# PSUM pool for the x transposes in the prologue of a two-layer GAT kernel that interleaves edge counting, head-0 projection and Strassen sums

A Trainium2 kernel in Tile, reviewed for correctness before it was run.

## The reference

~~~python
import numpy as np
import jax
import jax.numpy as jnp
def _softmax(x, axis=-1):
    return jax.nn.softmax(x, axis=axis)
def _gelu(x):
    return jax.nn.gelu(x, approximate=True)
def _silu(x):
    return jax.nn.silu(x)
def _sigmoid(x):
    return jax.nn.sigmoid(x)
def _layernorm(x, axis=-1, eps=1e-05):
    m = jnp.mean(x, axis=axis, keepdims=True)
    v = jnp.var(x, axis=axis, keepdims=True)
    return (x - m) / jnp.sqrt(v + eps)
def _scatter_add(tgt, idx, src, axis=0):
    return tgt.at[idx].add(src)
def _segment_sum(src, seg, n):
    return jax.ops.segment_sum(src, seg, n)
kernel_name = 'mk_gnn_resnorm_d1_gnn_r16_0762b3'
def setup_inputs(seed: int=0):
    np.random.seed(seed)
    _w = jnp.asarray
    def _rec_inputs():
        import jax
        import jax.numpy as jnp
        _gk = jax.random.key(seed)
        x = -0.0001538 + 1 * jax.random.normal(jax.random.fold_in(_gk, 1), (512, 768), jnp.float32)
        _s = jax.random.randint(jax.random.fold_in(_gk, 2), (8192,), 0, 512, jnp.int32)
        _d = jax.random.randint(jax.random.fold_in(_gk, 3), (8192,), 0, 512, jnp.int32)
        _loop = jnp.arange(512, dtype=jnp.int32)
        src = jnp.concatenate([_s, _d, _loop])
        dst = jnp.concatenate([_d, _s, _loop])
        _o = jnp.argsort(dst, stable=True)
        src = src[_o]
        dst = dst[_o]
        return (x, src, dst)
    x, src, dst = _rec_inputs()
    def _L0_gnn_setup():
        import jax, jax.numpy as jnp
        import numpy as np
        NEG_SLOPE = 0.2
        EPS = 1e-16
        N_NODES = 512
        N_EDGES = 4096
        D_IN = 768
        D_HID = 768
        H1 = 8
        H2 = 1
        def gat_layer(x, W, a_s, a_d, b, edge_index, concat):
            n = x.shape[0]
            H, C = a_s.shape
            h = (x @ W).reshape(n, H, C)
            src, dst = (edge_index[0], edge_index[1])
            alpha_s = jnp.einsum('nhc,hc->nh', h, a_s)
            alpha_d = jnp.einsum('nhc,hc->nh', h, a_d)
            e = jax.nn.leaky_relu(alpha_s[src] + alpha_d[dst], NEG_SLOPE)
            m = jax.ops.segment_max(e, dst, num_segments=n)
            e = jnp.exp(e - m[dst])
            denom = jax.ops.segment_sum(e, dst, num_segments=n)
            alpha = e / (denom[dst] + EPS)
            msg = h[src] * alpha[:, :, None]
            out = jax.ops.segment_sum(msg, dst, num_segments=n)
            out = out.reshape(n, H * C) if concat else out.mean(axis=1)
            return out + b
        key = jax.random.key(seed)
        ks = jax.random.split(key, 10)
        x = jax.random.normal(ks[0], (N_NODES, D_IN), dtype=jnp.float32)
        edge_list = jax.random.randint(ks[1], (2, N_EDGES), 0, N_NODES, dtype=jnp.int32)
        s = 0.05
        W1 = jax.random.normal(ks[2], (D_IN, H1 * D_HID), dtype=jnp.float32) * s
        a_src1 = jax.random.normal(ks[3], (H1, D_HID), dtype=jnp.float32) * s
        a_dst1 = jax.random.normal(ks[4], (H1, D_HID), dtype=jnp.float32) * s
        b1 = jnp.zeros((H1 * D_HID,), dtype=jnp.float32)
        W2 = jax.random.normal(ks[5], (H1 * D_HID, H2 * D_HID), dtype=jnp.float32) * s
        a_src2 = jax.random.normal(ks[6], (H2, D_HID), dtype=jnp.float32) * s
        a_dst2 = jax.random.normal(ks[7], (H2, D_HID), dtype=jnp.float32) * s
        b2 = jnp.zeros((H2 * D_HID,), dtype=jnp.float32)
        return {'x': x, 'W1': W1, 'a_src1': a_src1, 'a_dst1': a_dst1, 'b1': b1, 'W2': W2, 'a_src2': a_src2, 'a_dst2': a_dst2, 'b2': b2, 'edge_list': edge_list}
    _L0_gnn_all = _L0_gnn_setup()
    _L0_gnn_in = {k: v for k, v in _L0_gnn_all.items() if k in ('W1', 'a_src1', 'a_dst1', 'b1', 'W2', 'a_src2', 'a_dst2', 'b2')}
    del _L0_gnn_all
    return {'x': x, 'src': src, 'dst': dst, 'L0_gnn_W1': _L0_gnn_in['W1'], 'L0_gnn_a_src1': _L0_gnn_in['a_src1'], 'L0_gnn_a_dst1': _L0_gnn_in['a_dst1'], 'L0_gnn_b1': _L0_gnn_in['b1'], 'L0_gnn_W2': _L0_gnn_in['W2'], 'L0_gnn_a_src2': _L0_gnn_in['a_src2'], 'L0_gnn_a_dst2': _L0_gnn_in['a_dst2'], 'L0_gnn_b2': _L0_gnn_in['b2']}
def reference(x, src, dst, L0_gnn_W1, L0_gnn_a_src1, L0_gnn_a_dst1, L0_gnn_b1, L0_gnn_W2, L0_gnn_a_src2, L0_gnn_a_dst2, L0_gnn_b2):
    import jax
    import jax.numpy as jnp
    def _L0_gnn_ref(x, W1, a_src1, a_dst1, b1, W2, a_src2, a_dst2, b2, edge_list):
        import jax, jax.numpy as jnp
        import numpy as np
        NEG_SLOPE = 0.2
        EPS = 1e-16
        N_NODES = 512
        N_EDGES = 4096
        D_IN = 768
        D_HID = 768
        H1 = 8
        H2 = 1
        def gat_layer(x, W, a_s, a_d, b, edge_index, concat):
            n = x.shape[0]
            H, C = a_s.shape
            h = (x @ W).reshape(n, H, C)
            src, dst = (edge_index[0], edge_index[1])
            alpha_s = jnp.einsum('nhc,hc->nh', h, a_s)
            alpha_d = jnp.einsum('nhc,hc->nh', h, a_d)
            e = jax.nn.leaky_relu(alpha_s[src] + alpha_d[dst], NEG_SLOPE)
            m = jax.ops.segment_max(e, dst, num_segments=n)
            e = jnp.exp(e - m[dst])
            denom = jax.ops.segment_sum(e, dst, num_segments=n)
            alpha = e / (denom[dst] + EPS)
            msg = h[src] * alpha[:, :, None]
            out = jax.ops.segment_sum(msg, dst, num_segments=n)
            out = out.reshape(n, H * C) if concat else out.mean(axis=1)
            return out + b
        h = gat_layer(x, W1, a_src1, a_dst1, b1, edge_list, concat=True)
        h = jax.nn.elu(h)
        out = gat_layer(h, W2, a_src2, a_dst2, b2, edge_list, concat=True)
        return out
    edge_index = jnp.stack([src, dst])
    x = _layernorm(x + _L0_gnn_ref(x, L0_gnn_W1, L0_gnn_a_src1, L0_gnn_a_dst1, L0_gnn_b1, L0_gnn_W2, L0_gnn_a_src2, L0_gnn_a_dst2, L0_gnn_b2, edge_index), axis=-1)
    return x
_drawn_inputs = setup_inputs
def setup_inputs(seed=0):
    import zlib
    import numpy as np
    out = dict(_drawn_inputs(seed))
    spreads = {'L0_gnn_b1': (0.0, 0.1), 'L0_gnn_b2': (0.0, 0.1)}
    factors = {}
    for name, (base, spread) in spreads.items():
        noise = np.random.default_rng([zlib.crc32(name.encode()), seed]).standard_normal(out[name].shape)
        drawn = base * np.exp(spread * noise) if base else spread * noise
        out[name] = jnp.asarray(drawn.astype(out[name].dtype))
    for name, factor in factors.items():
        out[name] = (out[name] * factor).astype(out[name].dtype)
    return out
~~~

## The kernel before

This version deadlocked:

~~~text
DeadlockException: Deadlock detected!
Tile tr_596 (needed by I-597, InstMatmult from kernel.py::231) is waiting for a slot of tag 'tr' (without tag= or offset=, a tile's tag is its name) of pool 'tr' (bufs=2); all of that tag's slots are held by tr_257, tr_465.
If the tiles on a line above must be live at the same time, raise bufs= for their tag or give some of them another tag.
  line 542, in kernel: with _tile.TileContext(nc) as tc:
~~~

~~~python
from contextlib import ExitStack
import concourse.bass as bass
import concourse.tile as tile
from concourse import mybir
from concourse._compat import with_exitstack
from concourse.masks import make_identity
F32 = mybir.dt.float32
F16 = mybir.dt.float16
BF16 = mybir.dt.bfloat16
I32 = mybir.dt.int32
AF = mybir.ActivationFunctionType
ALU = mybir.AluOpType
AX = mybir.AxisListType
NEG_SLOPE = 0.2
EPS_DEN = 1e-16
EPS_LN = 1e-5
NO_EDGE = -1e30
@with_exitstack
def kernel_body(
    ctx: ExitStack,
    tc: tile.TileContext,
    x: bass.AP,
    src: bass.AP,
    dst: bass.AP,
    w1: bass.AP,
    a_src1: bass.AP,
    a_dst1: bass.AP,
    b1: bass.AP,
    w2: bass.AP,
    a_src2: bass.AP,
    a_dst2: bass.AP,
    b2: bass.AP,
    out: bass.AP,
):
    nc = tc.nc
    P = 128
    N, D = x.shape
    H = a_src1.shape[0]
    E = src.shape[0]
    NT = N // P
    DC = D // P
    HALF = D // 2
    EC = E // P
    EH = EC // 2
    HK = DC // 2
    HN = N // 2
    L, R = slice(0, HALF), slice(HALF, D)
    assert N == NT * P and NT == 4 and D == DC * P and E == EC * P and EC == 2 * EH and EH <= P
    assert N <= 512 and HALF <= 512 and DC == 2 * HK
    const = ctx.enter_context(tc.tile_pool(name="const", bufs=1))
    keep = ctx.enter_context(tc.tile_pool(name="keep", bufs=1))
    wpool = ctx.enter_context(tc.tile_pool(name="weights", bufs=1))
    hpool = ctx.enter_context(tc.tile_pool(name="hpool", bufs=2))
    small = ctx.enter_context(tc.tile_pool(name="small", bufs=4))
    mm = ctx.enter_context(tc.tile_pool(name="mm", bufs=5, space=bass.MemoryType.PSUM))
    tr = ctx.enter_context(tc.tile_pool(name="tr", bufs=2, space=bass.MemoryType.PSUM))
    bc = ctx.enter_context(tc.tile_pool(name="bc", bufs=1, space=bass.MemoryType.PSUM))
    ctx.enter_context(tc.manual_schedule())
    def row_bcast(ap_row):
        return bass.AP(tensor=ap_row.tensor, offset=ap_row.offset, ap=[[0, P], [1, D]])
    idx_i = const.tile([EH, 2, 2, P], I32, name="idx_i")
    for j, v in enumerate((dst, src)):
        nc.sync.dma_start(idx_i[:, j], v.rearrange("(r c p) -> c r p", p=P, c=EH))
    def load_x():
        t_ = hpool.tile([P, NT, D], F32, name="hs")
        for t in range(NT):
            nc.sync.dma_start(t_[:, t, :], x[t * P:(t + 1) * P, :])
        return t_
    W1, W2, A = {}, {}, {}
    def load_w(W, h, slot, block):
        W[h] = []
        for r in range(2):
            w = wpool.tile([P, HK, D], F32, name=f"{slot}{r}")
            for k in range(HK):
                nc.sync.dma_start(w[:, k, :], block(r * HK + k))
            W[h].append(w)
    def load_w1(h, slot="w1"):
        load_w(W1, h, slot, lambda k: w1[k * P:(k + 1) * P, h * D:(h + 1) * D])
    def load_w2(h):
        load_w(W2, h, "w2", lambda k: w2[h * D + k * P:h * D + (k + 1) * P, :])
    def load_a(h, a_s, a_d):
        A[h] = []
        for name, a in (("a_s", a_s), ("a_d", a_d)):
            v = wpool.tile([P, D], F32, name=name, bufs=2)
            nc.sync.dma_start(v, row_bcast(a))
            A[h].append(v)
    x_sb = hpool.tile([P, NT, D], F32, name="hs")
    W1[0] = [wpool.tile([P, HK, D], F32, name=f"w1{r}") for r in range(2)]
    for tiles, cols in (((2,), L), ((3,), R), ((0, 1), None)):
        for t in tiles:
            nc.scalar.dma_start(x_sb[:, t, :], x[t * P:(t + 1) * P, :])
        if cols is not None:
            for r in range(2):
                nc.sync.dma_start(W1[0][r][:, :, cols],
                                  w1[r * HK * P:(r + 1) * HK * P, cols].rearrange("(k p) d -> p k d", p=P))
    b1_rows = const.tile([H * DC, P], F32, name="b1_rows")
    nc.sync.dma_start(b1_rows, b1.rearrange("(j p) -> j p", p=P))
    load_w1(1, "w2")
    load_a(0, a_src1[0], a_dst1[0])
    load_a(1, a_src1[1], a_dst1[1])
    b2_bc = const.tile([P, D], F32, name="b2_bc")
    nc.sync.dma_start(b2_bc, row_bcast(b2))
    nodes = const.tile([P, N], F16, name="nodes")
    nc.gpsimd.iota(nodes, pattern=[[1, N]], base=0, channel_multiplier=0,
                   allow_small_or_imprecise_dtypes=True)
    ident = const.tile([P, P], F32, name="ident")
    make_identity(nc, ident)
    eps_ln = const.tile([P, 1], F32, name="eps_ln")
    nc.vector.memset(eps_ln, EPS_LN)
    ones = const.tile([P, 1], F32, name="ones")
    nc.vector.memset(ones, 1.0)
    far = const.tile([P, 1], F32, name="far")
    nc.vector.memset(far, -NO_EDGE)
    idx_f = const.tile([EH, 2, 2, P], F32, name="idx_f")
    nc.vector.tensor_copy(idx_f, idx_i)
    idx = const.tile([P, 2, EC], F32, name="idx")
    psi = tr.tile([P, 512], F32, name="tr")
    for j in range(2):
        for r in range(2):
            nc.tensor.transpose(psi[:, (2 * j + r) * EH:(2 * j + r + 1) * EH], idx_f[:, j, r, :],
                                ident[:EH, :EH])
    nc.vector.tensor_copy(idx, psi[:, :2 * EC].rearrange("p (j c) -> p j c", j=2))
    B = 32
    W = 2 * B
    first = [min(max(round(((c + 0.5) * P * N / E) / B - 1), 0), N // B - 2) for c in range(EC)]
    base = const.tile([P, EC], F32, name="base")
    runs = []
    for c in range(EC):
        if not runs or first[c] != first[runs[-1][0]]:
            runs.append([c, c])
        runs[-1][1] = c + 1
    for lo, hi in runs:
        nc.gpsimd.memset(base[:, lo:hi], float(first[lo] * B))
    rel = const.tile([P, EC], F16, name="rel")
    nc.vector.tensor_tensor(rel, idx[:, 0, :], base, op=ALU.subtract)
    below = const.tile([P, EC], F16, name="below")
    nc.vector.tensor_scalar(below, rel, 0.0, None, op0=ALU.is_lt)
    stray = const.tile([P, 1], F32, name="stray")
    nc.vector.scalar_tensor_tensor(below, rel, float(W), below, op0=ALU.is_ge, op1=ALU.add,
                                   accum_out=stray)
    pst = tr.tile([P, 512], F32, name="tr")
    nc.tensor.matmul(pst[:1, :1], stray, ones, start=True, stop=True)
    flag = const.tile([1, 1], I32, name="flag")
    nc.vector.tensor_copy(flag, pst[:1, :1])
    cnt = keep.tile([P, NT, N], F32, name="cnt")
    absent = keep.tile([P, NT, N], BF16, name="absent")
    xT = keep.tile([P, DC, N], F32, name="xT")
    xS = keep.tile([P, 3, HK, HN], F32, name="xS")
    scr = keep.tile([P, D], BF16, name="scr")
    def left(aT, s):
        a11, a12 = aT[:, :HK, :HN], aT[:, HK:, :HN]
        a21, a22 = aT[:, :HK, HN:], aT[:, HK:, HN:]
        tt = nc.vector.tensor_tensor
        return dict(P1=a11, P2=a12, P3=s[:, 2], P4=a22, P5=s[:, 0], P6=s[:, 1], P7=a21), [
            lambda: tt(s[:, 0], a21, a22, op=ALU.add),
            lambda: tt(s[:, 1], s[:, 0], a11, op=ALU.subtract),
            lambda: tt(a21, a11, a21, op=ALU.subtract),
            lambda: tt(s[:, 2], a12, s[:, 1], op=ALU.subtract),
        ]
    def right(W_, slot):
        lo, hi = W_
        b11, b12, b21, b22 = lo[:, :, L], lo[:, :, R], hi[:, :, L], hi[:, :, R]
        t1, t2, t4 = (wpool.tile([P, HK, HALF], F32, name=f"{slot}t{j}") for j in (1, 2, 4))
        tt = nc.vector.tensor_tensor
        return dict(P1=b11, P2=b21, P3=b22, P4=t4, P5=t1, P6=t2, P7=b12), [
            lambda: tt(t1, b12, b11, op=ALU.subtract),
            lambda: tt(t2, b22, t1, op=ALU.subtract),
            lambda: tt(b12, b22, b12, op=ALU.subtract),
            lambda: tt(t4, b21, t2, op=ALU.subtract),
        ]
    def product(ps, A_, B_, p, i, start):
        for k in range(HK):
            nc.tensor.matmul(ps[:, :HALF], A_[p][:, k, i * P:(i + 1) * P], B_[p][:, k, :],
                             start=start and k == 0, stop=k == HK - 1, skip_group_check=True)
    HS, AL, BC = {}, {}, {}
    def new_alpha(h):
        AL[h] = (small.tile([P, NT], F32, name="al_s"), small.tile([P, NT], F32, name="al_d"))
    def logits(h, feats, t):
        for al, a, sign in zip(AL[h], A[h], (1.0, -1.0)):
            nc.vector.scalar_tensor_tensor(scr, feats[:, t, :], sign, a, op0=ALU.mult,
                                           op1=ALU.mult, accum_out=al[:, t:t + 1])
    def projection(h, XA, B_):
        HS[h] = hs = hpool.tile([P, NT, D], F32, name="hs")
        new_alpha(h)
        bank = {}
        add = nc.vector.tensor_tensor
        def pair(p, i, start, empty):
            def multiply():
                if start:
                    bank[i] = mm.tile([P, 512], F32, name="mm")
                product(bank[i], XA, B_, p, i, start)
            return multiply, lambda: empty(i, bank[i][:, :HALF])
        steps = [
            ("P1", True, lambda i, ps: nc.scalar.copy(hs[:, 2 + i, L], ps)),
            ("P2", False, lambda i, ps: nc.scalar.copy(hs[:, i, L], ps)),
            ("P6", True, lambda i, ps: add(hs[:, i, R], hs[:, 2 + i, L], ps, op=ALU.add)),
            ("P7", True, lambda i, ps: add(hs[:, 2 + i, R], hs[:, i, R], ps, op=ALU.add)),
            ("P4", False, lambda i, ps: add(hs[:, 2 + i, L], hs[:, i, R], ps, op=ALU.add)),
            ("P5", True, lambda i, ps: add(hs[:, 2 + i, R], hs[:, 2 + i, R], ps, op=ALU.add)),
            ("P3", False, lambda i, ps: add(hs[:, i, R], hs[:, i, R], ps, op=ALU.add)),
        ]
        return [pair(p, i, start, empty) for p, start, empty in steps for i in range(2)]
    def second(h, A_, B_):
        bank = {}
        def pair(p, i, start, acc, new):
            def multiply():
                if start:
                    bank[i] = mm.tile([P, 512], F32, name="mm")
                product(bank[i], A_, B_, p, i, start)
            def empty():
                a, ps = acc(i), bank[i][:, :HALF]
                if new and h == 0:
                    nc.vector.tensor_copy(a, ps)
                else:
                    nc.vector.tensor_tensor(a, a, ps, op=ALU.add)
            return multiply, empty
        steps = [
            ("P1", True, lambda i: u2[:, i, :], True),
            ("P2", False, lambda i: h2[:, i, L], True),
            ("P6", True, lambda i: u2[:, i, :], False),
            ("P7", True, lambda i: h2[:, 2 + i, R], True),
            ("P4", False, lambda i: h2[:, 2 + i, L], True),
            ("P5", True, lambda i: h2[:, 2 + i, R], False),
            ("P3", False, lambda i: h2[:, i, R], True),
        ]
        return [pair(p, i, *rest) for p, *rest in steps for i in range(2)]
    def turn_x(t):
        for ks in (range(4), range(4, DC)):
            ps = tr.tile([P, 512], F32, name="tr")
            for j, k in enumerate(ks):
                nc.tensor.transpose(ps[:, j * P:(j + 1) * P], x_sb[:, t, k * P:(k + 1) * P], ident)
            nc.scalar.copy(xT[:, ks.start:ks.stop, t * P:(t + 1) * P],
                           ps[:, :len(ks) * P].rearrange("p (k n) -> p k n", n=P))
    b1T = const.tile([P, H * DC], F32, name="b1T")
    nb1T = const.tile([P, H * DC], F32, name="nb1T")
    def counted(t, ps):
        nc.scalar.copy(cnt[:, t, :], ps[:, :N])
        nc.scalar.activation(absent[:, t, :], ps[:, :N], AF.Relu, bias=far, scale=NO_EDGE)
    def whole_projection(h):
        HS[h] = hs = hpool.tile([P, NT, D], F32, name="hs")
        new_alpha(h)
        bank = {}
        def step(t, cols, r):
            def multiply():
                if r == 0:
                    bank[t, cols.start] = mm.tile([P, 512], F32, name="mm")
                ps = bank[t, cols.start][:, :HALF]
                for k in range(HK):
                    nc.tensor.matmul(ps, xT[:, r * HK + k, t * P:(t + 1) * P], W1[h][r][:, k, cols],
                                     start=r == 0 and k == 0, stop=r == 1 and k == HK - 1)
                if r == 1:
                    nc.scalar.copy(hs[:, t, cols], ps)
            return multiply
        groups = ((2, L), (3, L), (2, R), (3, R), (0, L), (0, R), (1, L), (1, R))
        return [step(t, cols, r) for t, cols in groups for r in range(2)]
    with tc.tile_pool(name="onehot", bufs=4) as ohp:
        order = []
        for g in range(NT):
            rs = [list(range(lo, hi)) for lo, hi in runs if lo * NT // EC == g]
            while any(rs):
                order.append([r.pop(0) for r in rs if r])
        hits = {}
        for c in range(EC):
            for k in range(2):
                hits[first[c] + k] = hits.get(first[c] + k, 0) + 1
        todo = dict(hits)
        cps, done = {}, 0
        od = ohp.tile([P, EC, W], BF16, name="odw", bufs=1)
        def destinations(lo, hi):
            hi = min(hi, EC)
            nc.vector.tensor_tensor(od[:, lo:hi, :],
                                    rel[:, lo:hi].unsqueeze(2).to_broadcast([P, hi - lo, W]),
                                    nodes[:, :W].unsqueeze(1).to_broadcast([P, hi - lo, W]),
                                    op=ALU.is_equal)
        def sources(wave):
            hot = {}
            for c in wave:
                hot[c] = ohp.tile([P, N], BF16, name="os", bufs=36)
                nc.vector.tensor_scalar(hot[c], nodes, idx[:, 1, c:c + 1], None, op0=ALU.is_equal)
            return hot
        def count(wave, hot):
            nonlocal done
            for k in range(2):
                for c in wave:
                    b = first[c] + k
                    t, r = b * B // P, b * B % P
                    if t not in cps:
                        cps[t] = tr.tile([P, 512], F32, name="tr")
                    nc.tensor.matmul(cps[t][r:r + B, :N], od[:, c, k * B:(k + 1) * B], hot[c],
                                     start=todo[b] == hits[b], stop=todo[b] == 1,
                                     tile_position=(0, r), skip_group_check=True)
                    todo[b] -= 1
            while done < NT and all(todo[b] == 0 for b in range(done * P // B, (done + 1) * P // B)):
                counted(done, cps[done])
                done += 1
        XA, xsums = left(xT, xS)
        B1, tsums = right(W1[1], "w2")
        items = whole_projection(0)
        turns = {0: 2, 2: 3, 8: 0, 12: 1}
        wholes = len(items)
        extra = {2: xsums[:2], 3: tsums[:2], 4: [*tsums[2:], lambda: logits(0, HS[0], 2)],
                 5: [lambda: logits(0, HS[0], 3)], 6: [*xsums[2:], lambda: logits(0, HS[0], 0)]}
        BW = 4
        batches = [order[i:i + BW] for i in range(0, len(order), BW)]
        pos, ready, quarter = 0, 0, EC // NT
        for n, batch in enumerate(batches):
            while ready <= max(c for wave in batch for c in wave):
                destinations(ready, ready + quarter)
                ready += quarter
            hot = [sources(wave) for wave in batch]
            for f in extra.pop(n, []):
                f()
            want = min(2 + ((n + 1) * (wholes + 4) * BW + len(order) - 1) // len(order), wholes + 4)
            while pos < want:
                if pos == wholes:
                    pairs = projection(1, XA, B1)
                    items += [lambda p=p: (p[0](), p[1]()) for p in pairs[:4]]
                if pos in turns:
                    turn_x(turns[pos])
                items[pos]()
                pos += 1
            if n == 2:
                psb = mm.tile([P, 512], F32, name="mm")
                nc.tensor.transpose(psb[:, :H * DC], b1_rows, ident[:H * DC, :H * DC])
                nc.scalar.copy(b1T, psb[:, :H * DC])
                nc.scalar.activation(nb1T, psb[:, :H * DC], AF.Copy, scale=-1.0)
            if n == 1:
                again = nc.values_load(flag[:1, :1], min_val=0, max_val=E)
            for wave, h_ in zip(batch, hot):
                count(wave, h_)
        assert not extra and pos == len(items) and done == NT
        logits(0, HS[0], 1)
        with tc.If(again != 0):
            for t in range(NT):
                ps = mm.tile([P, 512], F32, name="mm")
                for c in range(EC):
                    o1 = ohp.tile([P, P], BF16, name="od")
                    o2 = ohp.tile([P, N], BF16, name="os", bufs=36)
                    nc.vector.tensor_scalar(o1, nodes[:, t * P:(t + 1) * P], idx[:, 0, c:c + 1], None,
                                            op0=ALU.is_equal)
                    nc.vector.tensor_scalar(o2, nodes, idx[:, 1, c:c + 1], None, op0=ALU.is_equal)
                    nc.tensor.matmul(ps[:, :N], o1, o2, start=c == 0, stop=c == EC - 1)
                counted(t, ps)
    late = ctx.enter_context(tc.tile_pool(name="late", bufs=1))
    h2 = late.tile([P, NT, D], F32, name="h2")
    u2 = late.tile([P, 2, HALF], F32, name="u2")
    gT = late.tile([P, DC, N], F32, name="gT")
    gS = late.tile([P, 3, HK, HN], F32, name="gS")
    PT = late.tile([P, NT, N], F32, name="PT")
    work = ctx.enter_context(tc.tile_pool(name="work", bufs=2))
    def spread(h):
        BC[h] = bc.tile([P, 512], F32, name="bc")
        for t in range(NT):
            nc.tensor.transpose(BC[h][:, t * P:(t + 1) * P],
                                AL[h][0][:, t:t + 1].to_broadcast([P, P]), ident)
    def scores(h, t):
        return rank(lift(h, t), t)
    def lift(h, t):
        q = work.tile([P, N], F32, name="q", bufs=4)
        nc.scalar.activation(q, BC[h][:, :N], AF.Identity, bias=AL[h][1][:, t:t + 1], scale=-1.0)
        return q
    def rank(q, t):
        nc.vector.scalar_tensor_tensor(q, q, NEG_SLOPE, q, op0=ALU.mult, op1=ALU.min)
        nmax = small.tile([P, 1], F32, name="nmax")
        nc.vector.tensor_tensor_reduce(out=q, in0=q, in1=absent[:, t, :], scale=1.0, scalar=-NO_EDGE,
                                       op0=ALU.add, op1=ALU.min, accum_out=nmax)
        nc.scalar.activation(q, q, AF.Exp, bias=nmax, scale=-1.0)
        return q
    def weigh(q, t, scale=True):
        den = small.tile([P, 1], F32, name="den")
        nc.vector.scalar_tensor_tensor(q, q, 1.0, cnt[:, t, :], op0=ALU.mult, op1=ALU.mult,
                                       accum_out=den)
        rden = small.tile([P, 1], F32, name="rden")
        nc.vector.tensor_scalar(rden, den, EPS_DEN, None, op0=ALU.add)
        nc.vector.reciprocal(rden, rden)
        if scale:
            nc.vector.tensor_scalar(q, q, rden, None, op0=ALU.mult)
        return rden
    def turn(q, t):
        ps = tr.tile([P, 512], F32, name="tr")
        for s in range(NT):
            nc.tensor.transpose(ps[:, s * P:(s + 1) * P], q[:, s * P:(s + 1) * P], ident)
        nc.scalar.copy(PT[:, :, t * P:(t + 1) * P], ps[:, :N].rearrange("p (s d) -> p s d", d=P))
    def aggregate(h, c):
        ps = mm.tile([P, 512], F32, name="mm")
        for s in range(NT):
            nc.tensor.matmul(ps[:, :N], HS[h][:, s, c * P:(c + 1) * P], PT[:, s, :],
                             start=(s == 0), stop=(s == NT - 1))
        j = h * DC + c
        neg = work.tile([P, N], F32, name="neg")
        pos = work.tile([P, N], F32, name="pos")
        nc.scalar.activation(neg, ps[:, :N], AF.Relu, bias=nb1T[:, j:j + 1], scale=-1.0)
        nc.scalar.activation(pos, ps[:, :N], AF.Relu, bias=b1T[:, j:j + 1])
        nc.scalar.activation(neg, neg, AF.Exp, scale=-1.0)
        return lambda: nc.vector.scalar_tensor_tensor(gT[:, c, :], neg, -1.0, pos, op0=ALU.add, op1=ALU.add)
    pairs[4][0]()
    spread(0)
    q = [lift(0, t) for t in range(NT)]
    for n in range(5, 14):
        pairs[n][0]()
        if n == 5:
            for t in range(NT):
                rank(q[t], t)
        elif n < 10:
            weigh(q[n - 6], n - 6)
        pairs[n - 1][1]()
        if n in (7, 9, 10, 11):
            t = (n - 7) // 2 if n < 10 else n - 8
            turn(q[t], t)
        if n > 11:
            logits(1, HS[1], n - 10)
    pairs[13][1]()
    load_w2(0)
    B2, pending = right(W2[0], "w2")
    for h in range(H):
        last = h == H - 1
        if h + 2 < H:
            load_w1(h + 2)
            load_a(h + 2, a_src1[h + 2], a_dst1[h + 2])
        elif h + 2 == H:
            load_a(H, a_src2[0], a_dst2[0])
            new_alpha(H)
        else:
            xr = load_x()
        GA, gsums = left(gT, gS)
        finish = []
        for c in range(DC):
            finish.append(aggregate(h, c))
            if c:
                finish.pop(0)()
            if not last and c in (0, 2):
                logits(h + 1, HS[h + 1], c // 2)
            if c > 1 and pending:
                pending.pop(0)()
        pairs = second(h, GA, B2)
        for m, _ in pairs[:2]:
            m()
        pairs[0][1]()
        finish.pop(0)()
        gsums[0]()
        gsums[1]()
        pairs[1][1]()
        if not last:
            spread(h + 1)
        pairs[2][0]()
        gsums[2]()
        pairs[3][0]()
        gsums[3]()
        pairs[2][1]()
        pairs[3][1]()
        q = []
        for n in range(2, 7):
            for m, _ in pairs[2 * n:2 * n + 2]:
                m()
            if not last:
                if n < 6:
                    q.append(scores(h + 1, n - 2))
                if n > 2:
                    weigh(q[n - 3], n - 3)
            for i, (_, e) in enumerate(pairs[2 * n:2 * n + 2]):
                e()
                if last and n >= 4:
                    c, u = ((h2[:, 2 + i, L], u2[:, i, :]), (h2[:, 2 + i, R], u2[:, i, :]),
                            (h2[:, i, R], u2[:, i, :]))[n - 4]
                    nc.vector.tensor_tensor(c, c, u, op=ALU.add)
                    if n > 4:
                        logits(H, h2, 2 + i if n == 5 else i)
        if last:
            break
        if h + 1 < H:
            load_w2(h + 1)
        if h + 2 < H:
            B_, sums = right(W1[h + 2], "w1")
            pairs = projection(h + 2, XA, B_)
            B2, sums2 = right(W2[h + 1], "w2")
            for n in range(14):
                pairs[n][0]()
                if n < 2:
                    sums[2 * n]()
                    sums[2 * n + 1]()
                pairs[n][1]()
                if n in (1, 3, 5, 7):
                    turn(q[n // 2], n // 2)
                if n in (8, 9, 10, 12):
                    sums2.pop(0)()
                if n in (11, 13):
                    logits(h + 2, HS[h + 2], 2 + (n - 11) // 2)
        else:
            for t in range(NT):
                turn(q[t], t)
            B2, sums2 = right(W2[h + 1], "w2")
            for f in sums2:
                f()
    for t in range(NT):
        nc.gpsimd.tensor_tensor(xr[:, t, :], xr[:, t, :], b2_bc, op=ALU.add)
    spread(H)
    y = hpool.tile([P, NT, D], F32, name="hs")
    mv = small.tile([P, NT, nc.vector.BN_AGGR_DIM], F32, name="mv")
    q = [scores(H, 0), scores(H, 1)]
    rden = [weigh(q[0], 0, scale=False)]
    for t in range(NT):
        turn(q[t], t)
        if t + 2 < NT:
            q.append(scores(H, t + 2))
        if t + 1 < NT:
            rden.append(weigh(q[t + 1], t + 1, scale=False))
        st = small.tile([P, 2, nc.vector.BN_STATS_DIM], F32, name="st")
        for g, cols in enumerate((L, R)):
            ps = mm.tile([P, 512], F32, name="mm")
            for s in range(NT):
                nc.tensor.matmul(ps[:, :HALF], PT[:, s, t * P:(t + 1) * P], h2[:, s, cols],
                                 start=(s == 0), stop=(s == NT - 1))
            nc.vector.scalar_tensor_tensor(y[:, t, cols], ps[:, :HALF], rden[t], xr[:, t, cols],
                                           op0=ALU.mult, op1=ALU.add)
            nc.vector.bn_stats(st[:, g, :], y[:, t, cols])
        nc.vector.bn_aggr(mv[:, t, :], st)
    rstd = small.tile([P, NT], F32, name="rstd")
    nc.scalar.activation(rstd, mv[:, :, 1], AF.Sqrt, bias=eps_ln)
    nc.vector.reciprocal(rstd, rstd)
    for t in range(NT):
        nc.vector.tensor_scalar(y[:, t, :], y[:, t, :], mv[:, t, 0:1], rstd[:, t:t + 1],
                                op0=ALU.subtract, op1=ALU.mult)
        nc.sync.dma_start(out[t * P:(t + 1) * P, :], y[:, t, :])
_INS = ['x', 'src', 'dst', 'L0_gnn_W1', 'L0_gnn_a_src1', 'L0_gnn_a_dst1', 'L0_gnn_b1',
        'L0_gnn_W2', 'L0_gnn_a_src2', 'L0_gnn_a_dst2', 'L0_gnn_b2']
_OUTS = [((512, 768), 'float32')]
def kernel(**inputs):
    import numpy as _np
    import concourse.bacc as _bacc
    import concourse.tile as _tile
    from concourse import mybir as _mybir
    from concourse.bass_utils import run_bass_kernel_spmd as _run
    nc = _bacc.Bacc("TRN2", target_bir_lowering=False, num_devices=1)
    arrays, args = {}, []
    for name in _INS:
        a = _np.ascontiguousarray(inputs[name])
        arrays[f"in_{name}_dram"] = a
        args.append(nc.dram_tensor(f"in_{name}_dram", a.shape, _mybir.dt.from_np(a.dtype), kind="ExternalInput").ap())
    for i, (shape, dtype) in enumerate(_OUTS):
        dt = _mybir.dt.from_np(_np.dtype(dtype))
        args.append(nc.dram_tensor(f"out_{i}_dram", shape, dt, kind="ExternalOutput").ap())
    with _tile.TileContext(nc) as tc:
        kernel_body(tc, *args)
    r = _run(nc, [arrays], core_ids=[0])
    got = tuple(r.results[0][f"out_{i}_dram"] for i in range(len(_OUTS)))
    return got[0]
~~~

## The change

The prologue counts edges into PSUM, two node blocks at a time, while the tensor engine also transposes x block by block and projects head 0. The count accumulators stay open for many batches in the two `tr` banks, so the x transposes now take their banks from the five-deep `mm` pool, whose tiles are short-lived. The counting and the transposes can then proceed side by side without waiting for one another's banks.

~~~diff
--- before.py
+++ after.py
@@ -225,9 +225,9 @@
         ]
         return [pair(p, i, *rest) for p, *rest in steps for i in range(2)]
     def turn_x(t):
         for ks in (range(4), range(4, DC)):
-            ps = tr.tile([P, 512], F32, name="tr")
+            ps = mm.tile([P, 512], F32, name="mm")
             for j, k in enumerate(ks):
                 nc.tensor.transpose(ps[:, j * P:(j + 1) * P], x_sb[:, t, k * P:(k + 1) * P], ident)
             nc.scalar.copy(xT[:, ks.start:ks.stop, t * P:(t + 1) * P],
                            ps[:, :len(ks) * P].rearrange("p (k n) -> p k n", n=P))
~~~

## The check

The check is the build for the chip, then a run in the instruction-level simulator with its race detector on. The run must end, and the outputs must be finite and agree with the reference within bounds. The ways it can end:

A. it passes
B. a data race: two accesses to the same memory (SBUF, PSUM or DRAM) that nothing orders, a PSUM bank conflict among them
C. a semaphore race: a wait that different increments can meet, or an increment or clear that is not ordered with a wait and can change what the wait sees
D. deadlock or hang: instructions wait on each other for ever, whether the build finds the cycle, the simulator stops, or the run times out
E. NaN or inf turns up in an output or on the way
F. wrong values: finite, but they differ from the reference by more than the check allows
G. a read of memory that was never written or still holds another tile's data, or an access out of bounds
H. the build refuses the kernel: no space, an operand or instruction that the hardware rules do not allow, or a check of the builder such as low-precision accumulation
I. the chip stops the program with an error

## The review, before the run

**PSUM budget.** The pools use mm 5 + tr 2 + bc 1 = 8 banks, unchanged. `turn_x` needs at most 4·128 = 512 fp32 columns, which is one bank.

**Wave schedule.** E = 16896, so EC = 132. `first` gives runs of 12, 9, 8, 8 | 8, 9, 8, 8 | 8, 9, 8, 8 | 8, 9, 12 chunks. That makes 12 + 9 + 9 + 12 = 42 waves in 11 batches. `want` runs 4, 6, 8, 10, 12, 14, 16, 18, 20. The turns therefore fall in these batches:
- batch 0: blocks 2 and 3 (pos 0 and 2);
- batch 3: block 0 (pos 8);
- batch 5: block 1 (pos 12).

**The old deadlock.** After group 0, `cps[0]` is emptied. The first wave of group 1 opens `cps[2]` because run 7, k = 1 reaches b = 8. At batch 5, `cps[1]` and `cps[2]` hold both `tr` slots while `turn_x(1)` asks for a third. The large gap between tr_257 and tr_465 in the message fits this. Moving `turn_x` to `mm` closes it.

**`tr` from here on.** `cps[3]` first appears at wave 21, after `counted(1)` at the end of wave 20. At most two accumulators are open. Safe.

**`mm` slots.** Each `whole_projection` bank is opened at r = 0 and copied out at r = 1. `psb` and the transposes are emptied at once. `projection` and `second` keep two banks, with up to two more turning over. Five slots suffice, also inside the `If`.

**Other slots.**
- `hs` alternates between two slots, each predecessor's last read coming earlier in program order.
- `a_s`/`a_d`, `q` (4) and `bc` (1) recycle the same way.
- `os` needs 16 per batch out of 36.
- SBUF adds up to about 206 KiB, tight under 208.

**Accumulation bits.** The count matmuls write 32-row outputs at r = 0, 32, 64, 96, and each quadrant has its own start. The Trainium skill's PSUM page says the clear covers bank × written quadrants, so the neighbouring windows survive. P2, P4 and P3 accumulate deliberately on P1, P7 and P5. The Winograd signs check out, with t4 negated.

**Semaphores and races.** All waits are generated, and the diff adds none by hand. The write by `turn_x` of a region that an earlier instruction reads is ordered as a WAR dependency.

**Least trusted: `extra = {2: xsums[:2], ...`.** `left` returns four sums. The second is `tt(s[:, 1], s[:, 0], a11, op=ALU.subtract)`, with `a11 = aT[:, :HK, :HN]`, the columns of nodes 0–255. Those columns are written only by `turn_x(0)` and `turn_x(1)`.

At the start of batch 2, pos is 6. Only blocks 2 and 3 have been turned. The first sum, a21 + a22, needs just those and is fine. The second reads `a11` one batch before block 0 is turned and three before block 1.

Dependency tracking cannot rescue this. The read precedes the writes in program order, so no RAW edge exists; the later writes simply wait for the read. `xT` is allocated once, in the `keep` pool, which stays open from the start of the kernel, so these bytes belong to no earlier tile and have never been written.

The simulator holds NaN there, so `xS[:, 1]` becomes NaN and is never recomputed. In batch 6, `tt(s[:, 2], a12, s[:, 1], ...)` copies the NaN into the fourth sum. P6 and P3 of `projection(1, XA, B1)` use these as their stationary operands, so `HS[1][..., R]` turns NaN. The same `XA` serves every later head, and the result spreads through `gT` and `h2` to the output.

The sum at batch 6 that overwrites a21 is correctly placed: blocks 0 and 1 are turned and the projections of blocks 2 and 3 are done. The `logits` calls at batches 4, 5 and 6 also follow their copies.

The earlier build passed this point without complaint, since its scheduler stopped only at `turn_x(1)` in batch 5. The builder evidently accepts a read of the unwritten part of a tile. The fault should therefore surface in simulation, as NaN at or after that subtract. The only doubt is whether it is reported as NaN or as an unwritten read.

Chances: A 3, B 1, C 1, D 4, E 49, F 2, G 38, H 2, I 0.
Forecast: E.

## The result

The version read memory that it had not written, or went out of bounds.

~~~text
RuntimeError: Attempt to read data for sbuf tensor xT_165 (id: 32) accessed memory that's uninitialized
~~~

## The repair

A later version passed the same check. Against the failing version:

~~~diff
--- before.py
+++ after.py
@@ -296,10 +296,10 @@
         XA, xsums = left(xT, xS)
         B1, tsums = right(W1[1], "w2")
         items = whole_projection(0)
-        turns = {0: 2, 2: 3, 8: 0, 12: 1}
+        turns = {0: 2, 2: 3, 6: 0, 10: 1}
         wholes = len(items)
-        extra = {2: xsums[:2], 3: tsums[:2], 4: [*tsums[2:], lambda: logits(0, HS[0], 2)],
-                 5: [lambda: logits(0, HS[0], 3)], 6: [*xsums[2:], lambda: logits(0, HS[0], 0)]}
+        extra = {2: xsums[:1], 3: tsums[:2], 4: [*tsums[2:], lambda: logits(0, HS[0], 2)],
+                 5: [xsums[1], lambda: logits(0, HS[0], 3)], 6: [*xsums[2:], lambda: logits(0, HS[0], 0)]}
         BW = 4
         batches = [order[i:i + BW] for i in range(0, len(order), BW)]
         pos, ready, quarter = 0, 0, EC // NT
~~~

## Why

The fault is that the second Strassen sum of x is issued before the columns it reads have been written. Two tables disagree: `turns = {0: 2, 2: 3, 8: 0, 12: 1}` and `extra = {2: xsums[:2], ...`.

E is 16896, so EC is 132, and the run lengths give 42 waves in 11 batches. `want` is 4, 6, 8, 10, 12, 14 for batches 0 to 5. Positions 0–3 are therefore issued in batch 0, 4–5 in batch 1, 6–7 in batch 2, 8–9 in batch 3, 10–11 in batch 4 and 12–13 in batch 5. Blocks 2 and 3 of x are turned in batch 0, block 0 in batch 3 and block 1 in batch 5.

Within a batch, `for f in extra.pop(n, []):` comes before `while pos < want:`. At the start of batch 2 only blocks 2 and 3, columns 256–511 of `xT`, exist. `xsums[0]` adds `a21` and `a22`, which lie in those columns. `xsums[1]` is `tt(s[:, 1], s[:, 0], a11, op=ALU.subtract)`, and `a11 = aT[:, :HK, :HN]` covers columns 0–255. No copy into those columns has been issued yet. The later copies by `turn_x` come after the read, so tracking can only make them wait for it. `xT` is allocated once, in a pool that stays open from the start of the kernel, so those bytes belong to no earlier tile either. The message names `xT` as uninitialized, which fits this read.

No other read of `xT` comes too early. Each `whole_projection` step follows the turn of its own block. `xsums[2:]` run in batch 6, and the products on `XA` start at position 16.

The faulty tables stand unchanged in the version that deadlocked. That version stopped on a slot of tag `tr`, so the read was never reported. Moving `turn_x` to `mm` removed the deadlock and exposed the older fault.

In the repair, two edits work together. `xsums[1]` moves to batch 5, and `12: 1` becomes `10: 1`, so block 1 is turned in batch 4. Block 0 is turned before that. At the start of batch 5 all of `a11` is written, and `xsums[2:]` still follow in batch 6. The data dependence now runs from the writes to the read, so this is a cure and does not merely quiet the checker.

Moving only the sum to batch 5 would leave block 1 unwritten, because with `12: 1` it is turned later in that same batch. The change `8: 0` to `6: 0` is not needed for this fault, since position 8 already falls in batch 3. A smaller repair would keep the old `turns` and run `xsums[1:]` in batch 6 (not run).

The move to `mm` is still needed. By count, the repaired turns at positions 6 and 10 fall while two count accumulators hold both `tr` slots (not run).

The message gives no instruction and no offset. The identification of `xsums[1]` rests on the count above and on the repair, which touches only these tables.

## On a chip

By the code it would do harm: the subtract would take whatever bytes lie in those columns of `xT`, and `xS[:, 1]` and `xS[:, 2]` would feed P6 and P3 of heads 1 to 7, with nothing recomputing them. Unless those bytes happened to hold the right values, the results would be wrong, and nothing in the code would point at the place. No chip run is shown.

## The review in hindsight

The review found the cause: it named the `extra` line, the second sum, `a11`, and the batches in which blocks 0 and 1 are turned. It chose letter E where the result was G.

The step that went wrong is "The simulator holds NaN there, so `xS[:, 1]` becomes NaN", followed by "The fault should therefore surface in simulation, as NaN". It held it likelier that the read itself would be let through and the NaN reported later, though it named a report of an unwritten read as the other possibility and gave G 38. The question was how the check fails first, and the read precedes any result computed from it. The review's own sentence that the bytes "have never been written" describes case G as it stands.

Its remark that the earlier build passed this point "without complaint" bears on the builder and on the fault surfacing in simulation, which it did. It does not show in which form the simulator reports it, since that version ended in a deadlock and gave no run.

A smaller flaw concerns the spread of the damage. The review gives only `HS[1][..., R]`, but the P4 step adds `hs[:, i, R]` into `hs[:, 2 + i, L]`, so the left half of two blocks is spoiled too.

## What to carry to other kernels

When work is handed out from tables keyed by trip, compute for each entry which trips have already issued the writes of every region it reads, including the order of the parts within a trip. Dependency tracking orders a read only after writes that stand before it in the code; a read issued too early makes the write wait instead. A fix for a deadlock can uncover faults behind it, so unchanged lines need the same trace as the diff. When a read of unwritten bytes is found, bear in mind that the read itself may be reported before any NaN it would produce, as it was here.
